# A change to a kernel

A Trainium2 kernel in Tile. Each change is traced through the code before it is run; then its result is given, and at the end why.

## The inputs

The reference program's inputs, by name, type and shape:

~~~text
x: float32 [1250, 1024]
src: int32 [20000]
dst: int32 [20000]
L0_gnn_ln_in_g: float32 [1024]
L0_gnn_ln_in_b: float32 [1024]
L0_gnn_W1: float32 [1024, 512]
L0_gnn_b1: float32 [512]
L0_gnn_W2: float32 [512, 256]
L0_gnn_b2: float32 [256]
L0_gnn_layer_Wa: float32 [3, 256, 256]
L0_gnn_layer_ba: float32 [3, 256]
L0_gnn_layer_Wb: float32 [3, 256, 256]
L0_gnn_layer_bb: float32 [3, 256]
L0_gnn_layer_ng: float32 [3, 256]
L0_gnn_layer_nb: float32 [3, 256]
L0_gnn_Wd1: float32 [256, 512]
L0_gnn_bd1: float32 [512]
L0_gnn_Wd2: float32 [512, 1024]
L0_gnn_bd2: float32 [1024]
L0_gnn_out_g: float32 [1024]
L0_gnn_out_b: float32 [1024]
L1_gnn_W_self0: float32 [1024, 1024]
L1_gnn_W_neigh0: float32 [1024, 1024]
L1_gnn_b0: float32 [1024]
L1_gnn_W_self1: float32 [1024, 1024]
L1_gnn_W_neigh1: float32 [1024, 1024]
L1_gnn_b1: float32 [1024]
~~~

## The kernel

This version passes the check below. Parts that the changes do not touch are left out, as marked.

~~~python
from contextlib import ExitStack
import numpy as np
import concourse.bass as bass
import concourse.tile as tile
from concourse import mybir
from concourse.masks import make_identity
from concourse._compat import with_exitstack
F32 = mybir.dt.float32
F32R = mybir.dt.float32r
BF16 = mybir.dt.bfloat16
F16 = mybir.dt.float16
I32 = mybir.dt.int32
# ... lines 13 to 15 left out
PSUM = bass.MemoryType.PSUM
DRAM = bass.MemoryType.DRAM
P = 128
N = 1250
NG = 4
NN = N + NG
NT = 10
D = 1024
DH = 512
DB = 256
E = 20000
ET = (E + P - 1) // P
CAP = 4095
GT = 5
NGR = (ET + GT - 1) // GT
WIN = [(0, 16), (5, 21), (11, 31), (19, 39), (25, 51)]
GW, GWL = 50, 21
# ... lines 33 to 73 stand in the diff
        S.activation(sd[:n], mv[:n, 1:2], AF.Sqrt, bias=epsc[:n])
        rs = small.tile([P, 1], F32, name="rs")
        V.reciprocal(rs[:n], sd[:n])
        return rs
    def bnstats(src, n, width):
        k = (width + 511) // 512
        st = small.tile([P, 2, 6], F32, name="st")
        for i in range(k):
            V.bn_stats(st[:n, i, :], src[:n, i * 512:min(width, i * 512 + 512)])
        mv = small.tile([P, 2], F32, name="mv")
        V.bn_aggr(mv[:n], st[:n, :k, :])
        return mv
    def mm3(ps, a_hi, a_lo, b_hi, b_lo, start, stop):
        T.matmul(ps, a_hi, b_hi, start=start, stop=False)
        T.matmul(ps, a_hi, b_lo, start=False, stop=False)
        T.matmul(ps, a_lo, b_hi, start=False, stop=stop)
    def pst(name, tag="ps", dt=F32):
        return psp.tile([P, 512], dt, name=name, tag=tag)
    def wraw():
        return ring.tile([P, 512], F32, name="wraw")
    def split_w(raw, hi, lo, eng=V):
        S.activation(hi, raw, AF.Copy)
        return eng.tensor_sub(lo, raw, hi.bitcast(F32))
    def inv_std(vs, n):
        sd = small.tile([P, 1], F32, name="sd")
        S.activation(sd[:n], vs[:n, 0:1], AF.Sqrt, bias=epsc[:n], scale=1.0 / D)
        rs = small.tile([P, 1], F32, name="rs")
        V.reciprocal(rs[:n], sd[:n])
        return rs
    def row_stats(src, n, s1, junk):
        nm = small.tile([P, 1], F32, name="nmm")
        V.tensor_scalar(nm[:n], s1[:n], -1.0 / D, None, ALU.mult)
        vs = small.tile([P, 1], F32, name="vs")
        S.activation(junk[:n], src[:n], AF.Square, bias=nm[:n], accum_out=vs[:n])
        return nm, inv_std(vs, n)
    def normalize(t_, n, nm, rs):
        nb_ = small.tile([P, 1], F32, name="nb_")
        V.tensor_mul(nb_[:n], nm[:n], rs[:n])
        S.activation(t_[:n], t_[:n], AF.Identity, bias=nb_[:n], scale=rs[:n])
    def relu_split(ps, w, bias, hi, lo, pool, width, act, eng=V):
        y = pool.tile([P, width], F32, name="ysp", tag="ysp", bufs=2)
        S.activation(y[:, :w], ps[:, :w], AF.Relu, bias=bias)
        if act:
            S.activation(hi, y[:, :w], AF.Copy)
        else:
            V.tensor_copy(hi, y[:, :w])
        eng.tensor_sub(lo, y[:, :w], hi.bitcast(F32))
    def load_x_rows(dst, t):
        n = rz(t)
        nc.sync.dma_start(dst[:n], x[t * P:t * P + n])
        if n < P:
            nc.sync.dma_start(dst[n:n + NG], xg_d)
    Ap = tc.alloc_tile_pool(name="A1", bufs=1, reuse_waits="tile")
    S1 = tc.alloc_tile_pool(name="S1", bufs=1, reuse_waits="tile")
    epsc0 = S1.tile([P, 1], F32, name="epsc0")
    est = S1.tile([P, 2 * NGR * GT + 3 * (NGR + 1) + 3 * GT], I32, name="est")
    nc.sync.dma_start(est, es)
    ne, o = NGR * GT, 2 * NGR * GT
    esrc, edst = est[:, :ne], est[:, ne:o].rearrange("p (g j) -> p g j", j=GT)
    anc, atop, agap = (est[:, o + i * (NGR + 1):o + (i + 1) * (NGR + 1)] for i in range(3))
    o += 3 * (NGR + 1)
    woff, wwid, wend = (est[:, o + i * GT:o + (i + 1) * GT].unsqueeze(1).broadcast_to([P, NGR, GT])
                        for i in range(3))
    base, nbase = (anc[:, i:i + NGR].unsqueeze(2).broadcast_to([P, NGR, GT]) for i in range(2))
    xs = {}
    def fetch_x(t):
        xs[t] = S1.tile([P, D], F32, name=f"xs{t}", tag="xs", bufs=4)
        load_x_rows(xs[t], t)
# ... lines 142 to 150 stand in the diff
    fetch_x(2)
    def bn(t):
        st = small.tile([P, 2, 6], F32, name="st")
        for i in range(2):
            V.bn_stats(st[:, i], xs[t][:, i * 512:i * 512 + 512])
        return st
    def bn_mv(st, t):
        mv = small.tile([P, 2], F32, name="mv")
        V.bn_aggr(mv, st)
        return mv
    def bn_std(mv):
        sd = small.tile([P, 1], F32, name="sd")
        S.activation(sd, mv[:, 1:2], AF.Sqrt, bias=epsc)
        return mv, sd
    def bn_norm(t, mv, sd, cols=((0, D),)):
        rs = small.tile([P, 1], F32, name="rs")
        V.reciprocal(rs, sd)
        for lo, hi in cols:
            V.tensor_scalar(xs[t][:, lo:hi], xs[t][:, lo:hi], mv[:, 0:1], rs, ALU.subtract, ALU.mult)
            yield
    def warm_up(n):
        pw = pst("pw")
        for _ in range(n):
            T.matmul(pw[:, :256], iq[:, :P], iq[:, :256], start=True, stop=True)
    WA, WB = 0, 8
    order = {mybir.EngineType.DVE, mybir.EngineType.Activation, mybir.EngineType.Pool, mybir.EngineType.PE}
    with tc.high_priority(), tc.manual_schedule(engines=order):
        V.memset(epsc, EPS)
        S.activation(epsc0, epsc, AF.Sqrt)
        V.memset(ones, 1.0)
        iq = S1.tile([P, NT * WMAX], F16, name="iq")
        G.iota(iq, pattern=[[1, NT * WMAX]], base=1, channel_multiplier=0, allow_small_or_imprecise_dtypes=True)
        ir = S1.tile([P, P], BF16, name="ir")
        G.iota(ir, pattern=[[1, P]], base=0, channel_multiplier=0, allow_small_or_imprecise_dtypes=True)
        make_identity(nc, ident)
        dd, dn, blk = (S1.tile([P, NGR, GT], I32, name=nm_) for nm_ in ("dd", "dn", "blk"))
        va, vn = (S1.tile([P, NGR, GT], F32, name=nm_) for nm_ in ("va", "vn"))
        rp = S1.tile([P, NGR * GT, 2], BF16, name="rp")
        qp = S1.tile([P, NGR * GT, 2], F16, name="qp")
        q4 = S1.tile([P, NGR], F32, name="q4")
        vcnt = S1.tile([P, 1], F32, name="vcnt")
        anci = S1.tile([1, NGR + 1], I32, name="anci")
        ac, ad = (S1.tile([1, NGR + 1], F32, name=nm_) for nm_ in ("ac", "ad"))
        acnt = S1.tile([1, 2], F32, name="acnt")
# ... lines 195 to 204 left out
        V.scalar_tensor_tensor(va, vn, 1.0, va, ALU.mult, ALU.mult, accum_out=vcnt)
# ... lines 206 to 231 left out
    cb = S1.tile([P, NGR], F32, name="cb")
    carry = {}
    def ln_x(t):
# ... lines 235 to 237 left out
        if t in (0, 1, 2, 3, 5, 7, 9):
            mv = bnstats(xs[t], n, D)
            rs = stats_to_rstd(mv, n)
# ... lines 241 to 245 left out
        nm, rs = row_stats(xs[t], n, s1, junk)
        normalize(xs[t], n, nm, rs)
    pa = {}
# ... lines 249 to 270 left out
    def edge_tile(e):
        g, j = divmod(e, GT)
        R, Q = onehot[g]
        lo, hi = WIN[j]
# ... lines 275 to 281 left out
        dst = slice(0, GW) if g == 0 else bass.ds(bases[g - 1][0], w)
# ... lines 283 to 297 left out
        for _ in range(k):
# ... lines 299 to 310 left out
    with tc.If(flag > 0):
# ... lines 312 to 314 left out
        A = Ap.tile([P, NT, AW], F32R, name="A", tag="A")
        nc.sync.dma_start(A.bitcast(F32)[:, :, :NN], A_g)
    hpool = tc.alloc_tile_pool(name="H", bufs=1, side="right", reuse_waits="tile")
# ... lines 318 to 321 left out
    B1 = tc.alloc_tile_pool(name="B1", bufs=1, side="right", reuse_waits="tile")
# ... lines 323 to 328 left out
                raws[k] = B1.tile([P, DH], F32, name=f"w1r{k}", tag="yh" if k % 2 else "yl", bufs=2)
# ... lines 330 to 332 left out
    def split_W1(k):
        raw = raws[k]
# ... lines 335 to 337 left out
        return [B1.tile([P, 8, PW + 2], F32R, name=f"h0{s}{c}", tag=f"h0{s}", bufs=2) for s in "hl"]
    def transpose_x(c, ks=(0, 2, 4, 6)):
        tiles = PCH[c]
# ... lines 341 to 343 left out
        hi, lo = h0[c]
        for k in ks:
            pt = pst("pt").rearrange("p (k c) -> p k c", c=PW)
# ... lines 347 to 357 left out
    W2h, W2l = (hpool.tile([P, 4, DB], F32R, name=f"w2{s}", tag=f"h{s}0", bufs=2) for s in "hl")
    def load_W2():
        for i in range(2):
            raw = wraw().rearrange("p (k f) -> p k f", k=2)
# ... lines 362 to 364 left out
    def y_chunk(c, f, per):
        w = sum(gz(t) for t in PCH[c])
        if f % 2 == 0:
            yt[c, f // 2] = (B1.tile([P, 2, PW], F32R, name="yh", tag="yh", bufs=2),
                             B1.tile([P, 2, PW], F32R, name="yl", tag="yl", bufs=2))
        yh, yl = yt[c, f // 2]
        if c == 0:
            ps = first[f]
        else:
            ps = pst("ps_y")
            fs = slice(f * P, f * P + P)
# ... lines 376 to 380 left out
    hh, hl = new_h("i")
    def h_rows(t):
        n = gz(t)
        o = (t % 2) * P
        ps = pst("ps_h")
        for k in range(4):
            yh, yl = yt[t // 2, k // 2]
# ... lines 388 to 398 left out
    HEAD = 256
    with tc.manual_schedule(engines=order):
# ... lines 401 to 403 left out
        parts = [bn_norm(t, *std, ((0, HEAD), (HEAD, D))) for t, std in enumerate((std0, std1))]
        for part in 2 * parts:
            next(part)
# ... lines 407 to 411 left out
        for j in range(2):
            S.activation(h0[0][0][:, :, PW + j], vec[:, C_B:C_B + 8], AF.Copy)
            V.tensor_sub(h0[0][1][:, :, PW + j], vec[:, C_B:C_B + 8], h0[0][0][:, :, PW + j].bitcast(F32))
# ... lines 415 to 421 left out
        for f in range(4):
            first[f] = pst("ps_y", "ps" if f < 2 else "pa")
        for k in range(8):
            for f in range(4):
                fs = slice(f * P, f * P + P)
                mm3(first[f][:, :PW + 2], W1h[:, k, fs], W1l[:, k, fs], h0[0][0][:, k], h0[0][1][:, k],
# ... lines 428 to 431 left out
                codes(1)
                mv3 = bn_mv(bn(3), 3)
            if k == 2:
                transpose_x(0, (6,))
                split_W1(6)
                std3 = bn_std(mv3)
                split_W1(7)
                next(bn_norm(3, *std3))
                codes(2)
                ahead(2)
            if k == 6:
                transpose_x(1, (0,))
# ... lines 444 to 450 stand in the diff
        V.tensor_add(b1c[:, f:f + 1], first[f][:, PW:PW + 1], vec[:, C_B1 + f:C_B1 + f + 1])
    NC = len(PCH)
    SLOTS = 13
    for c in range(NC):
        for f in range(4):
            slot = 4 * (c - 1) + f
            y_chunk(c, f, -(-(ET - n_ed) // (SLOTS - slot)) if 0 <= slot < SLOTS else 0)
            if f == 0 and c > 0:
                for t in PCH[c - 1]:
                    h_rows(t)
            if 0 < c < NC - 1:
                transpose_x(c + 1, (2 * f,))
# ... lines 463 to 465 left out
            if slot == SLOTS - 1:
                for t in range(NT):
                    n = gz(t)
                    V.tensor_add(A[:n, t, t * P:t * P + n], A[:n, t, t * P:t * P + n].bitcast(F32), ident[:n, :n])
                with tc.If(flag > 0):
                    nc.sync.dma_start(A.bitcast(F32)[:, :, :NN], A_g)
    for t in PCH[NC - 1]:
        h_rows(t)
    B1.release()
    S1.release()
    WD2 = tc.alloc_tile_pool(name="WD2", bufs=1, reuse_waits="tile")
    asum = WD2.tile([P, NN], F32, name="asum", tag="wd2_3")
# ... lines 478 to 483 stand in the diff
            ps = pst("ps_d")
            T.matmul(ps[:, :w], ones, asum[:, c0:c0 + w], start=True, stop=True)
            V.tensor_scalar(asum[:, c0:c0 + w], ps[:, :w], -1.0, 1.0, ALU.add, ALU.max)
            nc.sync.dma_start(dg_d[:, c0:c0 + w], asum[:, c0:c0 + w])
    L = {}
    loads = {}
    def load_wab(i, eng=G):
        wh, wl = (B2.tile([P, 4, DB], F32R, name=f"wab{s}{i}", tag=f"w{i % 2}{s}") for s in "hl")
        for j, src in enumerate((Wa, Wb)):
            raw = wraw().rearrange("p (k f) -> p k f", k=2)
            nc.sync.dma_start(raw, src[i].rearrange("(k p) f -> p k f", p=P))
            split = split_w(raw, wh[:, 2 * j:2 * j + 2], wl[:, 2 * j:2 * j + 2], eng)
            loads["wab"] = split
        L[i] = dict(ps={}, w=(wh, wl))
    def begin_layer(i):
        ngc, nbc = (B2.tile([P, DB], F32, name=nm_, tag=nm_, bufs=1) for nm_ in ("ngc", "nbc"))
        bbr = wraw()[0:1, :DB]
        bbl = wraw()[0:1, :DB]
        bbc = B2.tile([2, DB], F32R, name="bbc", bufs=1)
        nc.sync.dma_start(bbr, bass.AP(tensor=bb.tensor, offset=bb.offset + i * DB, ap=[[DB, 1], [1, DB]]))
        split_w(bbr, bbc[0:1], bbl)
        nc.sync.dma_start(bbc[1:2].bitcast(F32), bbl)
        nc.sync.dma_start(ngc, bcast(ng[i], DB))
        loads["nb"] = nc.sync.dma_start(nbc, bcast(nb[i], DB))
        z = new_z(("zh", "zl")) + new_z(("z1h", "z1l")) if i else z_first + new_z(("z1h", "z1l"))
        L[i].update(vecs=(bbc, ngc, nbc), z=z)
    def new_z(names):
        return [[B2.tile([P, NN], F32R, name=f"{nm_}{k}", tag=f"{nm_}{k}") for k in range(2)] for nm_ in names]
    def agg(i, c, t0, t1, fs=(0, 1)):
        c0, w = CL[c]
        for f in fs:
            if t0 == 0:
                L[i]["ps"][c, f] = pst("ps_z", "pa")
            ps = L[i]["ps"][c, f]
            for t in range(t0, t1):
                n = gz(t)
                for s, hx in enumerate((hh, hl)):
                    T.matmul(ps[:, :w], hx[t // 5][:n, t % 5, f * P:(f + 1) * P], A[:n, t, c0:c0 + w],
                             start=(t == 0 and s == 0), stop=(t == NT - 1 and s == 1))
            if t1 == NT:
                zh, zl = L[i]["z"][:2]
                cs = slice(c0, c0 + w)
                S.activation(zh[f][:, cs], ps[:, :w], AF.Copy)
                V.tensor_sub(zl[f][:, cs], ps[:, :w], zh[f][:, cs].bitcast(F32))
    def z1_chunk(i, c):
        c0, w = CL[c]
        cs = slice(c0, c0 + w)
        zh, zl, z1h, z1l = L[i]["z"]
        wh, wl = L[i]["w"]
        for f in range(2):
# ... lines 534 to 537 left out
            bias = vec[:, C_BA + 2 * i + f:C_BA + 2 * i + f + 1]
            relu_split(ps, w, bias, z1h[f][:, cs], z1l[f][:, cs], B2, 512, f == 0)
    def z2_rows(i, t, nh, nl):
# ... lines 541 to 543 left out
        wh, wl = L[i]["w"]
        bbc, ngc, nbc = L[i]["vecs"]
        ps = pst("ps_z2")
# ... lines 547 to 550 left out
        mv = bnstats(ps, n, DB)
        rs = stats_to_rstd(mv, n)
# ... lines 553 to 560 left out
    def load_Wd1():
        wd1h, wd1l = (B2.tile([P, 2, DH], F32R, name=f"wd1{s}", tag=f"w1{s}") for s in "hl")
        wd1.extend((wd1h, wd1l))
        for k in range(2):
            raw = wraw()
            nc.sync.dma_start(raw, Wd1[k * P:(k + 1) * P])
            split_w(raw, wd1h[:, k], wd1l[:, k], G)
    def load_Wd2(k):
        both = WD2.tile([P, 2, D], F32R, name=f"wd2_{k}", tag=f"wd2_{k}")
        hi, lo = wd2[k] = both[:, 0], both[:, 1]
        for i in range(2):
            raw = wraw()
            fs = slice(i * 512, i * 512 + 512)
# ... lines 574 to 582 left out
    for t0, t1 in ((0, 8), (8, NT)):
        agg(0, 0, t0, t1)
        agg(0, 1, t0, t1)
    for i in range(3):
        nh, nl = new_h(i)
        def rows(*ts):
# ... lines 589 to 605 left out
        hh, hl = nh, nl
# ... lines 607 to 627 left out
    AD = Ap.tile([P, NT, AW], F32R, name="AD", tag="A")
# ... lines 629 to 633 left out
    def hidden_in(c):
        tiles = PCH[c]
        w = sum(gz(t) for t in tiles)
        if c:
            c0 = tiles[0] * P
# ... lines 639 to 649 left out
    def hidden(c):
        w = sum(gz(t) for t in PCH[c])
        th, tl = hT[c]
# ... lines 653 to 660 left out
    urow, vrow, stat = {}, {}, {}
    def decode_mm(t, between=None):
        n = gz(t)
        o = (t % 2) * P
        res = []
        for i in range(2):
            fs = slice(i * 512, i * 512 + 512)
            ps = pst("ps_dd")
            for k in range(4):
                dh, dl = d1[t // 2, k // 2]
                mm3(ps[:n], dh[:, k % 2, o:o + n], dl[:, k % 2, o:o + n], wd2[k][0][:, fs], wd2[k][1][:, fs],
                    k == 0, k == 3)
            res.append(ps)
            if between is not None and i == 0:
                transpose_x1(between)
        return res
    def decode_sum(t, res):
        n = gz(t)
        ut = urow[t]
        acc = small.tile([P, 2], F32, name="acc2")
        for i, ps in enumerate(res):
            fs = slice(i * 512, i * 512 + 512)
            V.scalar_tensor_tensor(ut[:n, fs], ps[:n], 1.0, ut[:n, fs], ALU.mult, ALU.add,
                                   accum_out=acc[:n, i:i + 1])
        s1 = small.tile([P, 1], F32, name="s1")
        V.tensor_add(s1[:n], acc[:n, 0:1], acc[:n, 1:2])
        stat[t] = row_stats(ut, n, s1, junk3)
    def decode_norms(t):
        n = gz(t)
        ut, vt = urow.pop(t), vrow[t]
        nm, rs = stat.pop(t)
        V.scalar_tensor_tensor(ut[:n], ut[:n], nm[:n], ogc[:n], ALU.add, ALU.mult)
        s2 = small.tile([P, 1], F32, name="s2")
        V.scalar_tensor_tensor(vt[:n], ut[:n], rs[:n], vt[:n], ALU.mult, ALU.add, accum_out=s2[:n])
        nm, rs = row_stats(vt, n, s2, ut)
        normalize(vt, n, nm, rs)
        nc.scalar.dma_start(x1_d[t, :n], vt[:n])
    for t in range(2):
        vrow[t] = hpool.tile([P, D], F32, name=f"vt{t}", tag=f"hl{t}", bufs=2)
        load_x_rows(vrow[t], t)
        urow[t] = hpool.tile([P, D], F32, name=f"ut{t}", tag=f"hh{t}", bufs=2)
        G.tensor_add(urow[t], vrow[t], bd2c)
        G.tensor_add(vrow[t], vrow[t], obc)
    def norm_consts(pool, *tags):
        ogc = pool.tile([P, D], F32, name="ogc", tag=tags[0])
        nc.sync.dma_start(ogc, bcast(og, D))
        return ogc, pool.tile([P, D], BF16, name="junk3", tag=tags[1])
# ... lines 708 to 710 left out
    rows(7)
    hidden_in(1)
    rows(8)
    rows(9)
    ogc, junk3 = norm_consts(B2, "w0h", "w0l")
    res = decode_mm(0)
    decode_sum(0, res)
    hidden_in(2)
    hidden(1)
    hidden_in(3)
    hidden(2)
    decode_norms(0)
    hidden_in(4)
    res = decode_mm(1)
    hidden(3)
    decode_sum(1, res)
    hidden(4)
    decode_norms(1)
# ... lines 729 to 745 stand in the diff
        n = gz(t)
        vt = vrow.pop(t)
        for g in range(2):
            pt = pst("pt3", "pa").rearrange("p (k c) -> p k c", c=P)
# ... lines 750 to 973 stand in the diff
    V, S, G, T = nc.vector, nc.scalar, nc.gpsimd, nc.tensor
    RD = 250
    with tc.tile_pool(name="gen", bufs=1, side="right") as g:
        ir = g.tile([P, P], F32, name="g_ir")
        G.iota(ir, pattern=[[1, P]], base=0, channel_multiplier=0, allow_small_or_imprecise_dtypes=True)
        iq = g.tile([P, NT * RD], F32, name="g_iq", tag="g_iq")
        G.iota(iq, pattern=[[1, NT * RD]], base=0, channel_multiplier=0, allow_small_or_imprecise_dtypes=True)
        ne = edges[0].shape[1]
        bi = g.tile([P, ne], I32, name="g_bi")
        ef = g.tile([P, 3, ne], F32, name="g_ef")
        V.tensor_scalar(bi, edges[0], 7, None, ALU.logical_shift_right)
        V.tensor_copy(ef[:, 1], bi)
        V.scalar_tensor_tensor(ef[:, 0], bi, float(-P), edges[0], ALU.mult, ALU.add)
# ... lines 987 to 989 left out
        for j in range(5):
            q = q2[:, j]
            V.tensor_scalar(q, ef[:, 2], float(-RD * j), None, ALU.add)
            V.tensor_scalar(v2, q, 0.0, None, ALU.is_ge)
            V.scalar_tensor_tensor(v2, q, float(RD), v2, ALU.is_lt, ALU.mult)
            V.scalar_tensor_tensor(q, ef[:, 1], float(RD), q, ALU.mult, ALU.add)
            V.scalar_tensor_tensor(q, q, 1.0, v2, ALU.add, ALU.mult)
            V.tensor_scalar(q, q, -1.0, None, ALU.add)
        R = g.tile([P, P], BF16, name="g_R")
        Q = g.tile([P, NT, RD], BF16, name="g_Q", tag="g_Q")
        with tc.For_i(0, ET, 1) as i:
            V.tensor_scalar(R, ir, ef[:, 0, bass.ds(i, 1)], None, ALU.is_equal)
            for j in range(5):
                V.tensor_scalar(Q.rearrange("p b d -> p (b d)"), iq, q2[:, j, bass.ds(i, 1)], None, ALU.is_equal)
                for m in range(5):
                    ps = psp.tile([P, 2, RD], F32, name="g_ps", tag="ps")
                    T.matmul(ps, R, Q[:, 2 * m:2 * m + 2], start=True, stop=True)
# ... lines 1007 to 1010 left out
        act = g.tile([P, NG, NT], F32, name="g_act")
        for j in range(NG):
# ... lines 1013 to 1015 left out
        V.tensor_reduce(row, actf, AX.X, ALU.add)
        tri = g.tile([P, P], F32, name="g_tri")
        prow = g.tile([P, P], F32, name="g_prow")
        G.iota(prow, pattern=[[1, P]], base=0, channel_multiplier=-1, allow_small_or_imprecise_dtypes=True)
        V.tensor_scalar(tri, prow, 0.0, None, ALU.is_gt)
        ps = psp.tile([P, 512], F32, name="g_pr", tag="ps")
        T.matmul(ps[:, 0:1], tri, row, start=True, stop=True)
        slot = g.tile([P, NG * NT + 1], F32, name="g_slot")
# ... lines 1024 to 1035 left out
        gp = [psp.tile([P, 512], F32, name=f"g_gp{c}", tag="ps") for c in range(3)]
        cj = g.tile([P, N], F32, name="g_cj", tag="g_row")
        for j in range(NG):
            for b in range(NT):
                V.tensor_scalar(cj, acc[:, b], float(-CAP * (j + 1)), 0.0, ALU.add, ALU.max)
                V.tensor_scalar(cj, cj, float(CAP), None, ALU.min)
                for c in range(3):
                    lo, hi = c * 418, min(N, c * 418 + 418)
# ... lines 1044 to 1046 left out
        for c in range(3):
            lo, hi = c * 418, min(N, c * 418 + 418)
# ... lines 1049 to 1066 left out
        for b in range(NT):
            n = rz(b)
            V.tensor_add(acc[:n, b, b * P:b * P + n], acc[:n, b, b * P:b * P + n], ident[:n, :n])
        V.tensor_add(gr[:, N:], gr[:, N:], ident[:NG, :NG])
        ar = g.tile([P, NN], F32R, name="g_ar", tag="g_row")
# ... lines 1072 to 1075 left out
        grr = g.tile([NG, NN], F32R, name="g_grr")
        V.tensor_copy(grr, gr)
        n0 = rz(NT - 1)
        nc.sync.dma_start(A_g[n0:n0 + NG, NT - 1], grr.bitcast(F32))
        px = [psp.tile([P, 512], F32, name=f"g_px{c}", tag="ps") for c in range(2)]
        xt = g.tile([P, D], F32, name="g_xt", tag="g_iq")
        for b in range(NT):
            n = rz(b)
            nc.sync.dma_start(xt[:n], x[b * P:b * P + n])
            for c in range(2):
                T.matmul(px[c][:NG], sel2[:n, b, :], xt[:n, c * 512:c * 512 + 512],
                         start=(b == 0), stop=(b == NT - 1))
        xg = g.tile([NG, D], F32, name="g_xg")
        for c in range(2):
            V.tensor_copy(xg[:, c * 512:c * 512 + 512], px[c][:NG])
        nc.sync.dma_start(xg_d, xg)
_PRE = "L0_gnn_"
_OUTS = [((1250, 1024), "float32")]
def kernel(**inputs):
# ... lines 1095 to 1098 left out
    a = {k: np.ascontiguousarray(v) for k, v in inputs.items()}
    def edges(v, fill):
        full = np.full(NGR * GT * P, fill, dtype=v.dtype)
        full[:E] = v
        return full.reshape(NGR * GT, P).T
    def cols(v):
        return v.reshape(-1, P).T
    bases = np.concatenate([[0], a["dst"][GT * P::GT * P], [NN]])
    tops = [AW - GW] * (NGR - 1) + [AW - GWL, NN]
    gaps = [GW] * (NGR - 1) + [GWL, 0]
    wins = [lo for lo, _ in WIN] + [hi - lo for lo, hi in WIN] + [0] * (GT - 1) + [1]
    consts = np.broadcast_to(np.concatenate([bases, tops, gaps, wins]).astype(a["dst"].dtype), (P, 3 * (NGR + 1 + GT)))
# ... lines 1111 to 1122 stand in the diff
    for name, v in named:
        arrays[f"in_{name}_dram"] = v
        args.append(nc.dram_tensor(f"in_{name}_dram", v.shape, _mybir.dt.from_np(v.dtype),
                                   kind="ExternalInput").ap())
    for i, (shape, dtype) in enumerate(_OUTS):
        dt = _mybir.dt.from_np(np.dtype(dtype))
        args.append(nc.dram_tensor(f"out_{i}_dram", shape, dt, kind="ExternalOutput").ap())
    with _tile.TileContext(nc) as tc:
        tile_gnn(tc, *args)
    r = _run(nc, [arrays], core_ids=[0])
    return r.results[0]["out_0_dram"]
~~~

## The check

Each version is built for the chip and then run in the instruction-level simulator with its race detector on. The run must end, and the outputs must be finite and agree with the reference within bounds. A version can fail by a data race, a semaphore race, a deadlock, NaN or inf, wrong values, a read of memory that it has not written, or a refusal by the build. The simulator fills memory that was never written with NaN and refuses most reads of bytes that still belong to an earlier tile. Tile gives a tile its slot at its first write; tiles of one tag take their slots in the order in which the code first writes them, while other ready work may be reordered; a deadlock over slots is found when the kernel is built.

## Change 1, to the kernel above

~~~diff
--- before.py
+++ after.py
@@ -33,41 +33,41 @@
 WMAX = 26
 AW = NN + 16
 CH = [(0, 418), (418, 418), (836, 418)]
+NH = 5
+NP = NT * P
+HD = D // 2
 CL = [(0, 384), (384, 512), (896, 358)]
 CL_T = [(0, 3), (3, 7), (7, 10)]
 PCH = [(0, 1), (2, 3), (4, 5), (6, 7), (8, 9)]
 PW = 256
 EPS = 1e-5
-C_G, C_B, C_B1, C_BA, C_BD1, C_L1B0 = 0, 8, 16, 20, 26, 30
-NVEC = 38
+C_G, C_B, C_B1, C_BA, C_BD1 = 0, 8, 16, 20, 26
+NVEC = 30
 def gz(t):
     return P if t < NT - 1 else N - (NT - 1) * P + NG
 def rz(t):
     return P if t < NT - 1 else N - (NT - 1) * P
 @with_exitstack
 def tile_gnn(ctx, tc, x, es, vecs, W1, W2, b2, Wa, Wb, bb, ng, nb, Wd1, Wd2, bd2, og, ob,
-             Ws0, Wn0, Ws1, Wn1, b1l, out):
+             Ws0, Wn0, b0l, Ws1, Wn1, b1l, out):
     nc = tc.nc
     V, S, G, T = nc.vector, nc.scalar, nc.gpsimd, nc.tensor
     dram = ctx.enter_context(tc.tile_pool(name="dram", bufs=1, space=DRAM))
     const = ctx.enter_context(tc.tile_pool(name="const", bufs=1))
     small = ctx.enter_context(tc.tile_pool(name="small", bufs=5))
     ring = ctx.enter_context(tc.tile_pool(name="ring", bufs=3))
-    psp = ctx.enter_context(tc.tile_pool(name="ps", bufs=4, space=PSUM))
+    psp = tc.alloc_tile_pool(name="ps", bufs=4, space=PSUM, reuse_waits="tile")
     A_d = dram.tile([P, NT, NN], F32, name="A_d")
     A_g = dram.tile([P, NT, NN], F32, name="A_g")
     xg_d = dram.tile([NG, D], F32, name="xg_d")
     x1_d = dram.tile([NT, P, D], F32, name="x1_d")
-    r_d = dram.tile([NT, P, D], F32, name="r_d")
-    h1_d = dram.tile([2, P, 4, NN], F32, name="h1_d")
+    h1_d = dram.tile([NT, P, D], F32, name="h1_d")
     def bcast(ap, n):
         return bass.AP(tensor=ap.tensor, offset=ap.offset, ap=[[0, P], [1, n]])
     vec = const.tile([P, NVEC], F32, name="vec")
     ident = const.tile([P, P], F32, name="ident")
-    identr = const.tile([P, P], F32R, name="identr")
     epsc = const.tile([P, 1], F32, name="epsc")
     ones = const.tile([P, P], F32, name="ones")
-    dinvc = const.tile([P, NT], F32, name="dinvc")
     onesr = const.tile([2, P], F32R, name="onesr")
     def stats_to_rstd(mv, n):
         sd = small.tile([P, 1], F32, name="sd")
@@ -142,9 +142,11 @@
     fetch_x(0)
     nc.sync.dma_start(vec, vecs)
     fetch_x(1)
-    zr = S1.tile([NG, 64], F32, name="zr")
+    zr = S1.tile([NP - NN, 64], F32, name="zr")
     G.memset(zr, 0.0)
-    nc.sync.dma_start(xg_d.rearrange("g (k c) -> g k c", c=64), zr.unsqueeze(1).broadcast_to([NG, D // 64, 64]))
+    for dst in (xg_d, x1_d[NT - 1, gz(NT - 1):], h1_d[NT - 1, gz(NT - 1):]):
+        k = dst.shape[0]
+        nc.sync.dma_start(dst.rearrange("g (k c) -> g k c", c=64), zr[:k].unsqueeze(1).broadcast_to([k, D // 64, 64]))
     raws = {k: wraw() for k in range(3)}
     for k in raws:
         nc.sync.dma_start(raws[k], W1[k * P:(k + 1) * P])
@@ -444,7 +446,6 @@
         transpose_x(1, (2,))
         some_edges(5)
         transpose_x(1, (4, 6))
-        V.tensor_copy(identr, ident)
         V.tensor_copy(onesr, ones[0:2])
         load_W2()
     for f in range(4):
@@ -478,6 +479,8 @@
     C3 = tc.alloc_tile_pool(name="C3", bufs=1, reuse_waits="tile")
     bd2c, obc = (C3.tile([P, D], F32, name=nm_) for nm_ in ("bd2c", "obc"))
     B2 = tc.alloc_tile_pool(name="B2", bufs=1, side="right", reuse_waits="tile")
+    identr = B2.tile([P, P], F32R, name="identr")
+    V.tensor_copy(identr, ident)
     dg_d = dram.tile([P, NN], F32, name="dg_d")
     def degrees():
         for c0, w in CL:
@@ -729,17 +732,19 @@
     B2.release()
     hpool.release()
     X1 = tc.alloc_tile_pool(name="X1", bufs=1, side="right", reuse_waits="tile")
-    x1h = X1.tile([P, 8, NN], F32R, name="x1h", tag="xh")
-    x1l = X1.tile([P, 8, NN], F32R, name="x1l", tag="xl")
+    XT = X1.tile([P, 8, NP], F32, name="XT")
+    G.memset(XT[:, :, NN:], 0.0)
+    WP = tc.alloc_tile_pool(name="WP", bufs=4, side="right", reuse_waits="tile")
+    TQ = tc.alloc_tile_pool(name="TQ", bufs=2, side="right", reuse_waits="tile")
     S3 = tc.alloc_tile_pool(name="S3", bufs=1, side="right", reuse_waits="tile")
     def decode_load(t):
         n = gz(t)
-        vt = vrow[t] = S3.tile([P, D], F32, name="vt", tag="vt", bufs=5)
+        vt = vrow[t] = S3.tile([P, D], F32, name="vt", tag="vt", bufs=4)
         if t < 2:
             nc.sync.dma_start(vt, x1_d[t])
             return
         load_x_rows(vt, t)
-        ut = urow[t] = S3.tile([P, D], F32, name="ut", tag="ut", bufs=4)
+        ut = urow[t] = S3.tile([P, D], F32, name="ut", tag="ut", bufs=3)
         G.tensor_add(ut[:n], vt[:n], bd2c[:n])
         G.tensor_add(vt[:n], vt[:n], obc[:n])
     def transpose_x1(t):
@@ -750,224 +755,281 @@
             for k in range(4):
                 kk = 4 * g + k
                 T.transpose(pt[:, k, :n], vt[:n, kk * P:(kk + 1) * P], ident[:n, :n])
-            ks, ns = slice(4 * g, 4 * g + 4), slice(t * P, t * P + n)
-            S.activation(x1h[:, ks, ns], pt[:, :, :n], AF.Copy)
-            V.tensor_sub(x1l[:, ks, ns], pt[:, :, :n], x1h[:, ks, ns].bitcast(F32))
-    def load_Wq(new, Wsrc, q, only=(0, 1)):
-        res = []
-        for kg in only:
-            hi, lo = new(2 * kg), new(2 * kg + 1)
-            for i in range(2):
-                rv = wraw().rearrange("p (k f) -> p k f", k=2)
-                k0 = kg * 4 + i * 2
-                nc.sync.dma_start(rv, Wsrc[k0 * P:(k0 + 2) * P, q * 256:(q + 1) * 256]
-                                  .rearrange("(k p) f -> p k f", p=P))
-                split_w(rv, hi[:, 2 * i:2 * i + 2], lo[:, 2 * i:2 * i + 2])
-            res.append((hi, lo))
-        return res
-    def d_slot(j):
-        return AD[:, j, :D].rearrange("p (k f) -> p k f", k=4)
-    Wq0, Wq1 = [], []
+            S.activation(XT[:, 4 * g:4 * g + 4, t * P:t * P + n], pt[:, :, :n], AF.Copy)
+    LAYER = [(Ws0, Wn0), (Ws1, Wn1)]
+    COLS = {1: ((0, 0), (1, 1), 1), 2: ((0, 0), None, 0), 3: ((0, 1), (1, 1), -1), 4: ((1, 0), (0, 0), -1),
+            5: ((1, 1), None, 0), 6: ((0, 0), (0, 1), 1), 7: ((1, 0), (1, 1), 1)}
+    ROWS = {1: ((0, 0), (1, 1), ALU.add), 2: ((0, 1), (1, 1), ALU.add), 3: ((0, 0), None, None),
+            4: ((1, 1), None, None), 5: ((0, 0), (1, 0), ALU.add), 6: ((0, 1), (0, 0), ALU.subtract),
+            7: ((1, 0), (1, 1), ALU.subtract)}
+    HN = NH * P
+    stage = wraw
+    def w_cols(i, M, k, slot, eng=G):
+        a, b, sign = COLS[M]
+        raw = stage()
+        nc.sync.dma_start(raw, LAYER[i][a[0]][k * P:(k + 1) * P, a[1] * HD:(a[1] + 1) * HD])
+        if b is not None:
+            other = stage()
+            nc.sync.dma_start(other, LAYER[i][b[0]][k * P:(k + 1) * P, b[1] * HD:(b[1] + 1) * HD])
+            eng.tensor_tensor(raw, raw, other, ALU.add if sign > 0 else ALU.subtract)
+        split_w(raw, slot[:, 0], slot[:, 1])
+        return slot
+    def w_slot():
+        return WP.tile([P, 2, HD], F32R, name="w", tag="w")
+    def t_pair(M, kp, eng=G):
+        ks = slice(2 * kp, 2 * kp + 2)
+        def part(which, half):
+            return (MT if which else XT)[:, ks, half * HN:(half + 1) * HN]
+        a, b, op = ROWS[M]
+        src = part(*a)
+        if b is not None:
+            other, src = src, R5.tile([P, 2, HN], F32, name="traw")
+            eng.tensor_tensor(src, other, part(*b), op)
+        hl = TQ.tile([P, 2, 2, HN], F32R, name="t", tag="q")
+        S.activation(hl[:, 0], src, AF.Copy)
+        V.tensor_sub(hl[:, 1], src, hl[:, 0].bitcast(F32))
+        return hl
+    def pairs_of(i, order):
+        todo = [(M, kp) for M in order for kp in range(4)]
+        made = {}
+        def upto(n):
+            while len(made) < min(n, len(todo)):
+                made[len(made)] = t_pair(*todo[len(made)])
+        return made, upto
+    w3 = {}
     for t in (2, 3):
         decode_load(t)
     ogc, junk3 = norm_consts(S3, "ogc", "junk3")
     for t in (0, 1):
         decode_load(t)
+    t3, t3_upto = pairs_of(0, [3])
     for t in range(2, NT + 1):
         if t < NT:
-            res = decode_mm(t, t - 4 if t >= 4 else None)
+            res = decode_mm(t, t - 3 if t >= 4 else None)
+        if t == 2:
+            transpose_x1(0)
         if t >= 3:
             decode_norms(t - 1)
         if t < NT:
             decode_sum(t, res)
             if t + 2 < NT:
                 decode_load(t + 2)
-        if t in (6, 7):
-            Wq0 += load_Wq(d_slot, Wn0, 0, (t - 6,))
-        if t in (9, 10):
-            Wq1 += load_Wq(lambda j: d_slot(4 + j), Wn0, 1, (t - 9,))
-    def new_Y(q):
-        return [[YP.tile([P, 5, 256], F32R, name=f"Y{s}{q}_{j}", tag=f"Y{s}{j}", bufs=2) for j in range(2)]
-                for s in "hl"]
-    def fill_Y(Yq, xh, xl, Wq, tiles=range(NT)):
-        yh, yl = Yq
-        for t in tiles:
-            n = gz(t)
-            ns = slice(t * P, t * P + n)
-            ps = pst("ps_Y")
-            for k in range(8):
-                wh, wl = Wq[k // 4]
-                mm3(ps[:n, :256], xh[:, k, ns], xl[:, k, ns], wh[:, k % 4], wl[:, k % 4], k == 0, k == 7)
-            S.activation(yh[t // 5][:n, t % 5], ps[:n, :256], AF.Copy)
-            V.tensor_sub(yl[t // 5][:n, t % 5], ps[:n, :256], yh[t // 5][:n, t % 5].bitcast(F32))
-    def make_Y(xh, xl, Wq, q):
-        Yq = new_Y(q)
-        fill_Y(Yq, xh, xl, Wq)
-        return Yq
+        if t in (6, 7, 8, 9):
+            w3[t - 6] = w_cols(0, 3, t - 6, w_slot(), V)
+        if t in (8, 9):
+            t3_upto(t - 7)
     C3.release()
     WD2.release()
-    YP = tc.alloc_tile_pool(name="Y", bufs=2, reuse_waits="tile")
-    Y = {q: new_Y(q) for q in (0, 1)}
-    fill_Y(Y[0], x1h, x1l, Wq0, range(0, 2))
-    transpose_x1(NT - 4)
-    fill_Y(Y[0], x1h, x1l, Wq0, range(2, 4))
-    transpose_x1(NT - 3)
-    fill_Y(Y[0], x1h, x1l, Wq0, range(4, 7))
-    transpose_x1(NT - 2)
-    fill_Y(Y[1], x1h, x1l, Wq1, range(3))
-    transpose_x1(NT - 1)
-    fill_Y(Y[1], x1h, x1l, Wq1, range(3, 7))
-    for q, w in ((0, Wq0), (1, Wq1)):
-        fill_Y(Y[q], x1h, x1l, w, range(7, NT))
-    S3.release()
-    W = tc.alloc_tile_pool(name="W", bufs=7, side="right", reuse_waits="tile")
-    def new_w(j):
-        return W.tile([P, 4, 256], F32R, name="wq", tag="w")
-    def load_Wf(Wsrc, f):
-        hi, lo = (W.tile([P, 8, P], F32R, name=f"wf{s}{f}", tag="w") for s in "hl")
-        for i in range(2):
-            rv = wraw().rearrange("p (k f) -> p k f", k=4)
-            nc.sync.dma_start(rv, Wsrc[i * 512:(i + 1) * 512, f * P:(f + 1) * P]
-                              .rearrange("(k p) f -> p k f", p=P))
-            split_w(rv, hi[:, 4 * i:4 * i + 4], lo[:, 4 * i:4 * i + 4])
-        return hi, lo
-    A = [AD[:, t, :NN] for t in range(NT)]
-    for t in range(NT):
+    Ap.release()
+    Ap = tc.alloc_tile_pool(name="A2", bufs=1, reuse_waits="tile")
+    R4 = tc.alloc_tile_pool(name="R4", bufs=1, reuse_waits="tile")
+    psp.release()
+    ps4 = tc.alloc_tile_pool(name="ps4", bufs=7, space=PSUM, reuse_waits="tile")
+    def pst(name, tag="p"):
+        return ps4.tile([P, 512], F32, name=name, tag=tag, bufs=7 if tag == "p" else 1)
+    def stage():
+        return R4.tile([P, HD], F32, name="stage", bufs=6)
+    def bias_rows(b):
+        bc = R4.tile([P, D], F32, name="bc")
+        nc.sync.dma_start(bc, bcast(b, D))
+        return bc
+    bc = bias_rows(b0l)
+    dgb = R4.tile([P, NN], F32, name="dgb")
+    nc.sync.dma_start(dgb, dg_d)
+    NA = 8
+    def new_A():
+        return (Ap.tile([P, NA, AW], F32R, name="Aa", tag="Aa"), Ap.tile([P, NT - NA, AW], F32R, name="Ab", tag="Ab"))
+    def A_of(t):
+        return A[0][:, t] if t < NA else A[1][:, t - NA]
+    def load_A(t):
         n = gz(t)
-        nc.sync.dma_start(A[t].bitcast(F32), A_d[:, t])
-        V.tensor_sub(A[t][:n, t * P:t * P + n], A[t][:n, t * P:t * P + n].bitcast(F32), ident[:n, :n])
-    S3 = tc.alloc_tile_pool(name="S4", bufs=1, side="right", reuse_waits="tile")
-    dgb = S3.tile([P, NN], F32, name="dgb")
-    nc.sync.dma_start(dgb, dg_d)
+        nc.sync.dma_start(A_of(t).bitcast(F32)[:, :NN], A_d[:, t])
+        V.tensor_sub(A_of(t)[:n, t * P:t * P + n], A_of(t)[:n, t * P:t * P + n].bitcast(F32), ident[:n, :n])
+    def c_half(pool, name, tag):
+        return pool.tile([P, NH, HD], F32, name=name, tag=tag, bufs=1)
+    def nodes(half, t):
+        return gz(t + NH * half)
+    in_order = tc.manual_schedule(engines={mybir.EngineType.PE})
+    in_order.__enter__()
+    def mm_k(pss, tl, k, w):
+        for t, ps in enumerate(pss):
+            n = slice(t * P, (t + 1) * P)
+            mm3(ps, tl[:, 0, k % 2, n], tl[:, 1, k % 2, n], w[:, 0], w[:, 1], k == 0, k == 7)
+    c12 = c_half(R4, "c12", "c12")
+    pss = [pst("ps_m") for _ in range(NH)]
+    A = new_A()
+    for k in range(8):
+        mm_k(pss, t3[k // 2], k, w3[k])
+        for t in range(NT * k // 8, NT * (k + 1) // 8):
+            load_A(t)
+        if k < 4:
+            w3[k + 4] = w_cols(0, 3, k + 4, w_slot())
+        if k in (1, 3):
+            t3_upto(k // 2 + 3)
+        if 0 < k < 4:
+            transpose_x1(k + 6)
+    for t in range(NH):
+        V.tensor_add(c12[:, t], pss[t], bc[:, HD:])
     for c0, w in CH:
         V.reciprocal(dgb[:, c0:c0 + w], dgb[:, c0:c0 + w])
-    m = (NT - 1) * P
-    nc.sync.dma_start(dinvc[:, :NT - 1], dg_d[0:1, :m].rearrange("o (t p) -> p (o t)", p=P))
-    nc.sync.dma_start(dinvc[:NN - m, NT - 1:], dg_d[0:1, m:].rearrange("o p -> p o"))
-    V.reciprocal(dinvc[:, :NT - 1], dinvc[:, :NT - 1])
-    V.reciprocal(dinvc[:NN - m, NT - 1:], dinvc[:NN - m, NT - 1:])
-    def self_T(f, c):
-        c0, w = CH[c]
-        wh, wl = Wf
-        ps = pst("ps_S")
-        for k in range(8):
-            mm3(ps[:, :w], wh[:, k], wl[:, k], x1h[:, k, c0:c0 + w], x1l[:, k, c0:c0 + w], k == 0, k == 7)
-        return ps
-    def agg_T(f, c):
-        c0, w = CH[c]
-        yh, yl = Y[f // 2]
-        o = (f % 2) * P
-        ps = pst("ps_A", "pa")
-        for t in range(NT):
-            n = gz(t)
-            for s, y in enumerate((yh, yl)):
-                T.matmul(ps[:, :w], y[t // 5][:n, t % 5, o:o + P], A[t][:n, c0:c0 + w],
-                         start=(t == 0 and s == 0), stop=(t == NT - 1 and s == 1))
-        return ps
-    def b0c(f):
-        return vec[:, C_L1B0 + f:C_L1B0 + f + 1]
-    def combine(psA, s_ap, f, c, hi, lo):
-        c0, w = CH[c]
-        zz = S3.tile([P, 418], F32, name="zz", tag="zz", bufs=2)
-        V.tensor_mul(zz[:, :w], psA[:, :w], dgb[:, c0:c0 + w])
-        V.tensor_add(zz[:, :w], zz[:, :w], s_ap)
-        S.activation(hi, zz[:, :w], AF.Relu)
-        V.scalar_tensor_tensor(lo, zz[:, :w], 0.0, hi.bitcast(F32), ALU.max, ALU.subtract)
-    for f in range(4):
-        Wf = load_Wf(Ws0, f)
+    S3.release()
+    R5 = tc.alloc_tile_pool(name="R5", bufs=1, side="right", reuse_waits="tile")
+    MT = R5.tile([P, 8, NP], F32, name="MT")
+    G.memset(MT[:, :, NN:], 0.0)
+    def load_q(rows, f, parts=((0, NT),)):
+        raw = R5.tile([P, NT, P], F32, name="qraw")
+        q = TQ.tile([P, 2, NT, P], F32R, name="q", tag="q")
+        for t0, t1 in parts:
+            nc.sync.dma_start(raw[:, t0:t1], rows[t0:t1, :, f * P:(f + 1) * P].rearrange("t p f -> p t f"))
+        for t0, t1 in parts:
+            S.activation(q[:, 0, t0:t1], raw[:, t0:t1], AF.Copy)
+            V.tensor_sub(q[:, 1, t0:t1], raw[:, t0:t1], q[:, 0, t0:t1].bitcast(F32))
+        return q
+    def mean_T(q, f, between=None):
+        pss = [pst("ps_A") for _ in CH]
+        every = [(c, t) for c in range(len(CH)) for t in range(NT)]
+        if between is not None:
+            every.sort(key=lambda ct: ct[::-1])
+        for c, t in every:
+            n, (c0, w) = gz(t), CH[c]
+            if between is not None and c == 0:
+                between(t)
+            for s in range(2):
+                T.matmul(pss[c][:, :w], q[:n, s, t], A_of(t)[:n, c0:c0 + w], start=(t == 0 and s == 0),
+                         stop=(t == NT - 1 and s == 1))
         for c, (c0, w) in enumerate(CH):
-            psS = self_T(f, c)
-            ss = S3.tile([P, 418], F32, name="ss", tag="ss", bufs=1)
-            S.activation(ss[:, :w], psS[:, :w], AF.Identity, bias=b0c(f))
-            psA = agg_T(f, c)
-            ht = S3.tile([P, 2, 418], F32R, name="ht", tag="ht", bufs=1)
-            combine(psA, ss[:, :w], f, c, ht[:, 0, :w], ht[:, 1, :w])
-            for s in range(2):
-                nc.sync.dma_start(h1_d[s, :, f, c0:c0 + w], ht[:, s, :w].bitcast(F32))
-    for q in (2, 3):
-        Wq = load_Wq(new_w, Wn0, q)
-        Y[q] = make_Y(x1h, x1l, Wq, q)
-    s0_d = dram.tile([4, P, NN], F32, name="s0_d")
-    for f in range(4, 8):
-        Wf = load_Wf(Ws0, f)
-        for c, (c0, w) in enumerate(CH):
-            psS = self_T(f, c)
-            ss = S3.tile([P, 418], F32, name="ss", tag="ss", bufs=1)
-            S.activation(ss[:, :w], psS[:, :w], AF.Identity, bias=b0c(f))
-            nc.sync.dma_start(s0_d[f - 4, :, c0:c0 + w], ss[:, :w])
-    h1h = X1.tile([P, 8, NN], F32R, name="h1h", tag="xh")
-    h1l = X1.tile([P, 8, NN], F32R, name="h1l", tag="xl")
-    for k in range(4):
-        nc.sync.dma_start(h1h[:, k].bitcast(F32), h1_d[0, :, k])
-        nc.sync.dma_start(h1l[:, k].bitcast(F32), h1_d[1, :, k])
-    for f in range(4, 8):
-        for c, (c0, w) in enumerate(CH):
-            cs = slice(c0, c0 + w)
-            if c % 2:
-                ss = S3.tile([P, 418], F32, name="ss", tag="ss", bufs=1)
-            else:
-                ss = S3.tile([P, 2, 418], F32R, name="ht", tag="ht", bufs=1)[:, 0].bitcast(F32)
-            nc.sync.dma_start(ss[:, :w], s0_d[f - 4, :, cs])
-            psA = agg_T(f, c)
-            combine(psA, ss[:, :w], f, c, h1h[:, f, cs], h1l[:, f, cs])
-    S3.release()
-    S3 = tc.alloc_tile_pool(name="S5", bufs=1, side="right", reuse_waits="tile")
-    def finish(t, st, rt, psA, xb):
-        m = rz(t)
-        V.scalar_tensor_tensor(rt[:m, 768:], psA[:m, :256], dinvc[:m, t:t + 1], xb[:m], ALU.mult, ALU.add)
-        V.bn_stats(st[:m, 3], rt[:m, 768:])
+            V.tensor_mul(MT[:, f, c0:c0 + w], pss[c][:, :w], dgb[:, c0:c0 + w])
+    def h1_row(c, half, t, cols):
+        n, tt = nodes(half, t), t + NH * half
+        S.activation(c[:n], c[:n], AF.Relu)
+        nc.scalar.dma_start(h1_d[tt, :n, cols * HD:(cols + 1) * HD], c[:n])
+    def h1_T(c, half, t, cols):
+        n, tt = nodes(half, t), t + NH * half
+        pt = pst("pt3", "pa").rearrange("p (k c) -> p k c", c=P)
+        for k in range(4):
+            T.transpose(pt[:, k, :n], c[:n, k * P:(k + 1) * P], ident[:n, :n])
+        S.activation(XT[:, 4 * cols:4 * cols + 4, tt * P:tt * P + n], pt[:, :, :n], AF.Copy)
+    stats = {}
+    def out_stats(c, half, t, cols):
+        n, tt = rz(t + NH * half), t + NH * half
+        if tt not in stats:
+            stats[tt] = small.tile([P, 2, 6], F32, name="st6", bufs=NT + 1)
+        V.bn_stats(stats[tt][:n, cols], c[:n])
+    def out_row(cs, half, t):
+        n, tt = rz(t + NH * half), t + NH * half
         mv = small.tile([P, 2], F32, name="mv")
-        V.bn_aggr(mv[:m], st[:m])
+        V.bn_aggr(mv[:n], stats.pop(tt)[:n])
         sd = small.tile([P, 1], F32, name="sd")
-        S.activation(sd[:m], mv[:m, 1:2], AF.Sqrt, bias=epsc[:m])
-        V.tensor_scalar(rt[:m, :384], rt[:m, :384], mv[:m, 0:1], None, ALU.subtract)
+        S.activation(sd[:n], mv[:n, 1:2], AF.Sqrt, bias=epsc[:n])
         rs = small.tile([P, 1], F32, name="rs")
-        V.reciprocal(rs[:m], sd[:m])
-        S.activation(rt[:m, :384], rt[:m, :384], AF.Copy, scale=rs[:m])
-        V.tensor_scalar(rt[:m, 384:], rt[:m, 384:], mv[:m, 0:1], rs[:m], ALU.subtract, ALU.mult)
-        nc.sync.dma_start(out[t * P:t * P + m], rt[:m])
-    for q in range(4):
-        b1lc = S3.tile([P, 256], F32, name="b1lc", bufs=1)
-        nc.sync.dma_start(b1lc, bcast(b1l[q * 256:(q + 1) * 256], 256))
-        Wn = load_Wq(new_w, Wn1, q)
-        yh, yl = make_Y(h1h, h1l, Wn, 10 + q)
-        Wq = load_Wq(new_w, Ws1, q)
-        for t in range(NT):
-            n = gz(t)
-            m = rz(t)
-            ns = slice(t * P, t * P + m)
-            qs = slice(q * 256, q * 256 + 256)
-            psS = pst("ps_S1")
-            for k in range(8):
-                wh, wl = Wq[k // 4]
-                mm3(psS[:m, :256], h1h[:, k, ns], h1l[:, k, ns], wh[:, k % 4], wl[:, k % 4], k == 0, k == 7)
-            psA = pst("ps_A1", "pa")
-            for tt in range(NT):
-                nn = gz(tt)
-                for s, y in enumerate((yh, yl)):
-                    T.matmul(psA[:m, :256], A[tt][:nn, ns], y[tt // 5][:nn, tt % 5],
-                             start=(tt == 0 and s == 0), stop=(tt == NT - 1 and s == 1))
-            xb = S3.tile([P, 256], F32, name="xb", tag="xb", bufs=2)
-            nc.sync.dma_start(xb[:m], x1_d[t, :m, qs])
-            G.tensor_add(xb[:m], xb[:m], b1lc[:m])
-            V.tensor_add(xb[:m], psS[:m, :256], xb[:m])
-            if q < 3:
-                V.scalar_tensor_tensor(xb[:m], psA[:m, :256], dinvc[:m, t:t + 1], xb[:m], ALU.mult, ALU.add)
-                nc.sync.dma_start(r_d[t, :m, qs], xb[:m])
-            else:
-                st = small.tile([P, 4, 6], F32, name="st4")
-                rt = S3.tile([P, D], F32, name="rt", tag="rt", bufs=3)
-                nc.sync.dma_start(rt[:m, :768], r_d[t, :m, :768])
-                for i in range(3):
-                    V.bn_stats(st[:m, i], rt[:m, i * 256:i * 256 + 256])
-                if t > 0:
-                    finish(*last)
-                last = t, st, rt, psA, xb
-    finish(*last)
-    S3.release()
-    W.release()
+        V.reciprocal(rs[:n], sd[:n])
+        for j, c in enumerate(cs):
+            V.tensor_scalar(c[:n], c[:n], mv[:n, 0:1], rs[:n], ALU.subtract, ALU.mult)
+            nc.sync.dma_start(out[tt * P:tt * P + n, j * HD:(j + 1) * HD], c[:n])
+    def residual(c, half, cols):
+        for t in range(NH):
+            n = nodes(half, t)
+            nc.sync.dma_start(c[:n, t], x1_d[t + NH * half, :n, cols * HD:(cols + 1) * HD])
+        for t in range(NH):
+            n = nodes(half, t)
+            G.tensor_add(c[:n, t], c[:n, t], bc[:n, cols * HD:(cols + 1) * HD])
+    ADDS = {3: ((12, 1), (22, 1)), 6: ((22, 1),), 2: ((21, 1), (22, -1)), 1: ((22, 1), (11, 1)),
+            4: ((21, 1), (11, 1)), 5: ((12, 1), (11, -1)), 7: ((11, 1),)}
+    WHERE = {11: (0, 0), 12: (0, 1), 21: (1, 0), 22: (1, 1)}
+    done = []
+    def transposes(most=1):
+        for _ in range(min(most, len(done))):
+            c, half, cols, t = done.pop(0)
+            h1_T(c[:, t], half, t, cols)
+    for i in range(2):
+        last = i == 1
+        order = [3, 6, 2, 1, 4, 5, 7] if last else [6, 2, 1, 4, 5, 7]
+        ends = {}
+        for M in order:
+            for blk, _ in ADDS[M]:
+                ends[blk] = M
+        rows = h1_d if last else x1_d
+        steps = [(M, k) for M in order for k in range(8)]
+        W = {}
+        def w_upto(n):
+            while len(W) < min(n, len(steps)):
+                W[len(W)] = w_cols(i, *steps[len(W)], w_slot())
+        tp, t_upto = pairs_of(i, order)
+        fs = (4, 5, 6, 7, 0, 1, 2, 3) if last else range(8)
+        if last:
+            bc = bias_rows(b1l)
+        q = load_q(rows, fs[0], ((0, NH), (NH, NT - 1), (NT - 1, NT)))
+        def between(t):
+            transposes()
+            if last and t == 4:
+                for tt in range(NA, NT):
+                    load_A(tt)
+        for j, f in enumerate(fs):
+            nq = load_q(rows, fs[j + 1]) if j < 7 else None
+            if j == 7:
+                t_upto(1)
+            mean_T(q, f, between if j == 0 else None)
+            q = nq
+            if j >= 4:
+                w_upto(j - 3)
+        if last:
+            c12 = c_half(R4, "c12", "c12")
+        cb = Ap.tile([P, 2 * NH, HD], F32, name="cb", tag="Aa")
+        C = {12: c12, 22: cb[:, :NH], 21: cb[:, NH:], 11: c_half(Ap, "c11", "Ab")}
+        if last:
+            residual(C[12], 0, 1)
+            residual(C[22], 1, 1)
+        fresh = {21, 11, 22} if not last else set()
+        for s, (M, k) in enumerate(steps):
+            if k == 0:
+                pss = [pst("ps_m") for _ in range(NH)]
+            mm_k(pss, tp.get(s // 2), k, W[s])
+            if k == 7:
+                for t in range(NH):
+                    for blk, sign in ADDS[M]:
+                        half, cols = WHERE[blk]
+                        n = nodes(half, t)
+                        c = C[blk][:n, t]
+                        if blk not in fresh:
+                            src = c
+                        elif blk == 22:
+                            src = c12[:n, t]
+                        else:
+                            src = bc[:n, cols * HD:(cols + 1) * HD]
+                        if sign > 0:
+                            V.tensor_add(c, pss[t][:n], src)
+                        else:
+                            V.tensor_sub(c, src, pss[t][:n])
+                        if ends[blk] != M:
+                            continue
+                        if last:
+                            out_stats(C[blk][:, t], half, t, cols)
+                            if blk in (21, 11):
+                                out_row((C[blk][:, t], C[blk + 1][:, t]), half, t)
+                        else:
+                            h1_row(C[blk][:, t], half, t, cols)
+                            done.append((C[blk], half, cols, t))
+                fresh -= {blk for blk, _ in ADDS[M]}
+            elif not last:
+                transposes()
+                if M == 5 and k == 6:
+                    A = new_A()
+                if M == 7:
+                    load_A(k)
+            if last and M == 3 and k == 4:
+                residual(C[21], 1, 0)
+            if last and M == 6 and k == 4:
+                residual(C[11], 0, 0)
+            w_upto(s + 5)
+            if k % 2 == 0:
+                t_upto(s // 2 + 2)
+    in_order.__exit__(None, None, None)
+    R5.release()
+    R4.release()
+    ps4.release()
+    TQ.release()
+    WP.release()
     X1.release()
-    YP.release()
     Ap.release()
 def general_adjacency(tc, psp, acc, edges, ident, ones, x, A_g, xg_d):
     nc = tc.nc
@@ -1111,12 +1173,12 @@
     es = np.ascontiguousarray(np.concatenate([edges(a["src"], 0), edges(a["dst"], -1), consts], axis=1))
     vecs = np.ascontiguousarray(np.concatenate(
         [cols(a[_PRE + "ln_in_g"]), cols(a[_PRE + "ln_in_b"]), cols(a[_PRE + "b1"]),
-         cols(a[_PRE + "layer_ba"]), cols(a[_PRE + "bd1"]), cols(a["L1_gnn_b0"])], axis=1))
+         cols(a[_PRE + "layer_ba"]), cols(a[_PRE + "bd1"])], axis=1))
     named = [("x", a["x"]), ("es", es), ("vecs", vecs)]
     for k in ("W1", "W2", "b2", "layer_Wa", "layer_Wb", "layer_bb", "layer_ng", "layer_nb", "Wd1", "Wd2",
               "bd2", "out_g", "out_b"):
         named.append((k, a[_PRE + k]))
-    for k in ("W_self0", "W_neigh0", "W_self1", "W_neigh1", "b1"):
+    for k in ("W_self0", "W_neigh0", "b0", "W_self1", "W_neigh1", "b1"):
         named.append(("l1_" + k, a["L1_gnn_" + k]))
     nc = _bacc.Bacc("TRN2", target_bir_lowering=False, num_devices=1, dynamic_dma_scratch_size=2048)
     arrays, args = {}, []
~~~

### Trace

1. Hunks in order.
- Constants: `NH = 5`, `NP = 1280`, `HD = 512`, `NVEC` 30; `psp` becomes a releasable pool; `h1_d` becomes [10,128,1024]; `r_d`, `dinvc` and the `const` copy of `identr` go; argument `b0l` is added.
- `zr` grows to 26 rows and also zeroes rows 102 to 127 of tile 9 of `x1_d` and `h1_d`.
- The `identr` copy is removed from the early block.
- `identr` is allocated and written in `B2`.
- Large hunk: `XT` replaces `x1h`/`x1l`; pools `WP`, `TQ`, `A2`, `R4`, `R5`, `ps4`; tags `vt` 4, `ut` 3, `w` 4, `q` 2, `p` 7, `pa` 1, `Aa`, `Ab`, `c12`; seven block products per layer; TensorE in manual order.
- Host: `b0` leaves `vecs` and becomes an input.

2. Host and zero fill. `vecs` has 8+8+4+6+4 = 30 columns, equal to `NVEC`. `gz(9)` = 98+4 = 102, so the pad is 26 rows, equal to `NP - NN`. Pad columns of `XT` and `MT` are memset. Closed.

3. Rebinding of `pst` and `stage`. `w_cols` and `transpose_x1` read the names at call time. `decode_mm` uses the old `psp`; after `psp.release()` the new `pst` takes 7 + 1 = 8 banks. `AD` is used at lines 629 to 660, which are left out; the printed lines show no use after `Ap.release()`.

4. Decode loop with `vt` at 4 slots. First writes go vt2, vt3, vt0, vt1. At t=2 `transpose_x1(0)` frees vt0 before `decode_load(4)`. t=3: `decode_load(5)` needs vt1, freed by `transpose_x1(1)` in the middle of `decode_mm(4)`, which needs nothing of vt5. vt6 waits on transpose 2 (t=5), vt9 on transpose 5 (t=8). Transposes 1 to 6 run at t=4..9; 7, 8, 9 run at k=1..3 of the next loop. Each transpose t-3 follows `decode_norms(t-3)`. Does the GpSimd add on vt5 block anything? Transpose 1 needs only the vt1 load. `ut`: ut5 reuses ut2, whose last use is `decode_norms(2)` at t=3, earlier. No cycle.

5. Early product M=3. `t3_upto(1)` at t=8 reads `XT[:, 0:2, 0:640]`, tiles 0 to 4, transposed by t=7. `w3[0..3]` fill 4 slots; `w3[k+4]` is made after `mm_k(k)` frees slot k. `t3[2]` is made at k=1 and `t3[3]` at k=3, each after the matmuls that free its slot. `b` is None, so `R5` is not touched before it exists. Five `p` banks plus `pa`. Fine.

6. Algebra. With rows X11, X21 (`XT` halves), X12, X22 (`MT` halves) and weights B11, B12 (self), B21, B22 (neighbour): M1 = (X11+X22)(B11+B22); M2 = (X21+X22)B11; M3 = X11(B12−B22); M4 = X22(B21−B11); M5 = (X11+X12)B22; M6 = (X21−X11)(B11+B12); M7 = (X12−X22)(B21+B22). `ADDS` gives C11 = M1+M4−M5+M7, C12 = M3+M5, C21 = M2+M4, C22 = M1−M2+M3+M6, which is Strassen's scheme. In layer 0, C22 seeds from `c12` (M3 plus bias) at M6, before M5 alters `c12`. Bias columns match `cols`.

7. Does layer 0 overwrite `XT` before it is read? `h1_T` writes `XT`. Ends: 22 at M1, 21 at M4, 12 at M5, 11 at M7. `done` receives block 22 at s=23; transposes run during M4 and write half 1, k 4 to 7. Later readers: M4 reads MT half 1; M5 reads XT half 0 and MT half 0; M7 reads MT only. Block 21 writes half 1 during M5, harmless. Block 12 writes half 0 during M7; the last M5 pair (index 19) was made at s=36. Block 11 goes in `between` of layer 1. No stale or early overwrite.

8. Tags `Aa` and `Ab`. `cb` (tag `Aa`) is first written at M6 end, after all `mean_T` reads of A. `new_A()` at M5, k=6; `load_A(0)` at M7, k=0 needs `cb` released. Block 22 transposes: M4 k=0..4; block 21: M5 k=0..4. Both precede M7, so the slot frees. `Ab` is held by `c11` until its five transposes. `between(t)` pops one at t=0..4, and `load_A(8)`, `load_A(9)` follow the fifth; matmuls for t=8 come later in TensorE order. `load_A(k)` sits in the `elif` of `if k == 7:`, so it runs for k=0..6 only.

9. Count of reloads. Tiles 0 to 6 load in M7; `range(NA, NT)` loads 8 and 9. Who loads tile 7 of the new `Aa`? At k=7 the `if k == 7:` branch is taken and `elif not last:` is skipped, so `load_A(7)` never runs. No other printed call covers it: the first loop's `load_A` wrote the earlier A. In layer 1 `mean_T` issues `T.matmul(pss[c][:, :w], q[:n, s, t], A_of(t)[:n, c0:c0 + w], ...)` with t=7, that is `A[0][:, 7]`. The slot is sized to the larger tile, `Aa` at 8×1270×4 = 40640 bytes; row 7 covers bytes 35560 to 40640, beyond the 20480 bytes of `cb`. Those bytes were last written by the first `Aa` tile and hold the same adjacency values, but the new tile never wrote them. The simulator refuses most reads of bytes that still belong to an earlier tile. This happens on every schedule.

10. Slot cycle in layer 1 on `q`. `load_q(fs[0])` waits for an M7 pair slot; `nq` takes the other. At j=7 `t_upto(1)` runs before `mean_T(q, fs[7])`: layer 0 reads k 0,1 of XT; `fs[7]` = 7 or 3, so `MT[:, 0:2]` is not pending. The slot of q6 is free. `w_upto(s+5)` reuses slot s after its matmuls. The new `c12` waits on block 12's transposes in M7, done. No deadlock appears.

11. DRAM and space. `h1_d` is written by `h1_row` and read by `load_q`; Tile tracks the DRAM tile. Peak SBUF late: XT 40960, MT 40960, WP 16384, TQ 20480, traw 5120, qraw 5120, Aa 40640, Ab 10240, stage 12288, bc 4096, dgb 5016, c12 10240, ring 6144: 217688 bytes, plus `const` near 1.7 KiB and `small`. Active size is 229376 less a 2048 scratch, 227328, so about 5 KiB remain. During decode the total is not formed here; at the M3 loop S3 (34 KiB) stands in place of R5 (50 KiB).

12. Weighing. The algebra, slot orders and bank count close. A build refusal over space or pool release order is possible but not shown. The certain fault is the read of tile 7 of the reloaded `Aa` in the first `mean_T` of layer 1, bytes that the new tile never wrote. The forecast is a refused read of another tile's data.

Verdict before the run: it reads memory that it has not written, or goes out of bounds (chance of passing: 10 in 100).

### Result

The version read memory that it had not written, or went out of bounds.

~~~text
RuntimeError: Attempt to read data for sbuf tensor Aa_7195 (id: 973) accessed memory that's potentially conflicting with
  - Aa_5284 (line 841, id: 792)
~~~

## Trying a fix

Step 9 found it: `Aa_7195` is the reloaded `Aa`, `Aa_5284` (line 841) the earlier holder of its unwritten row 7. The reload must cover every tile; `NA = 7` makes `load_A(k)` fill rows 0 to 6 and `range(NA, NT)` load tiles 7 to 9.

~~~diff
--- before.py
+++ after.py
@@ -837,5 +837,5 @@
     dgb = R4.tile([P, NN], F32, name="dgb")
     nc.sync.dma_start(dgb, dg_d)
-    NA = 8
+    NA = 7
     def new_A():
         return (Ap.tile([P, NA, AW], F32R, name="Aa", tag="Aa"), Ap.tile([P, NT - NA, AW], F32R, name="Ab", tag="Ab"))
~~~

Tile 7 moves to `Ab` and loads at t = 4, after the fifth transpose frees `c11` and before its first matmul at t = 7, so no slot cycle arises. `Aa` becomes 35560 bytes, above the 20480 of `cb`; `Ab` becomes 15240, above the 10240 of `c11`. Rounded up to 32 bytes each, their sum falls from 50880 to 50848. The remaining risk is a fault in layer 1 that the refused read hid, such as a race or wrong values. Chance of passing: 86 in 100.

The patched version passed the check.

The run confirms the cause: with every row of the reloaded tiles written, no refusal is left and no second fault shows. This cures the fault, though the patched version was not run on a chip.

## Why change 1 failed

The deciding rule is the check's own: most reads of bytes that still belong to an earlier tile are refused, this matmul's among them, whatever values they hold.

Before the change both of the last layers read `A = [AD[:, t, :NN] for t in range(NT)]`, whose ten rows one straight loop over `range(NT)` filled, with no branch and no new allocation between the layers.

By the code only the checker objects: the tag has one slot, and row 7 still holds what the first `load_A(7)` left, the same values. On a chip this is not run.

The trace in hindsight. Step 9 decided it, prepared by step 8; both hold. The refusal names an `Aa` tile, not `cb`, as step 9's byte count implied.

The doubts of step 12 over space and pool release order are settled: the failing version was already built, and the patched version keeps the same pools, with `Aa` and `Ab` together 32 bytes smaller. Step 3 rested on left-out lines for the uses of `AD`; it was wrong that all of lines 629 to 660 are left out, since 634 to 638 and 650 to 652 are printed, and they do not name `AD`. Step 11 guessed that `dynamic_dma_scratch_size=2048` is the per-partition reserve, and did not form the decode-phase total.

To carry over. When a tile is allocated again under a shared tag and refilled piecewise, list the indices that each loop or branch really reaches, the last trip under an `if`/`elif` included, and compare them with every index read. Equal bytes left by the earlier tile do not count as written.
